# A change to a kernel

A Trainium2 kernel in Tile. Each change is traced through the code before it is run; then its result is given, and at the end why.

## The inputs

From the reference program:

~~~python
kernel_name = 'mk_gnn_preln_d1_gnn_r8_1a4c0d'
_drawn_inputs = setup_inputs
def setup_inputs(seed: int=0):
    np.random.seed(seed)
    _w = jnp.asarray
    def _rec_inputs():
        import jax
        import jax.numpy as jnp
        _gk = jax.random.key(seed)
        x = -0.0005121 + 1.001 * jax.random.normal(jax.random.fold_in(_gk, 1), (6250, 64), jnp.float32)
        _s = jax.random.randint(jax.random.fold_in(_gk, 2), (100000,), 0, 6250, jnp.int32)
        _d = jax.random.randint(jax.random.fold_in(_gk, 3), (100000,), 0, 6250, jnp.int32)
        _loop = jnp.arange(6250, dtype=jnp.int32)
        src = jnp.concatenate([_s, _d, _loop])
        dst = jnp.concatenate([_d, _s, _loop])
        _o = jnp.argsort(dst, stable=True)
        src = src[_o]
        dst = dst[_o]
        edge_attr_64 = -8.16379e-05 + 0.999858 * jax.random.normal(jax.random.fold_in(_gk, 12), (206250, 64), jnp.float32)
        return (x, src, dst, edge_attr_64)
    x, src, dst, edge_attr_64 = _rec_inputs()
    def _L0_gnn_setup():
        import jax, jax.numpy as jnp
        import numpy as np
        N_NODES = 6250
        N_EDGES = 200000
        HID = 64
        key = jax.random.key(seed)
        ks = jax.random.split(key, 8)
        node_feat = jax.random.normal(ks[0], (N_NODES, HID), dtype=jnp.float32)
        edge_feat = jax.random.normal(ks[1], (N_EDGES, HID), dtype=jnp.float32)
        src = jax.random.randint(ks[2], (N_EDGES,), 0, N_NODES, dtype=jnp.int32)
        dst = jax.random.randint(ks[3], (N_EDGES,), 0, N_NODES, dtype=jnp.int32)
        s1 = 1.0 / np.sqrt(HID)
        s2 = 1.0 / np.sqrt(2 * HID)
        W1 = jax.random.uniform(ks[4], (HID, 2 * HID), jnp.float32, -s1, s1)
        b1 = jax.random.uniform(ks[5], (2 * HID,), jnp.float32, -s1, s1)
        W2 = jax.random.uniform(ks[6], (2 * HID, HID), jnp.float32, -s2, s2)
        b2 = jax.random.uniform(ks[7], (HID,), jnp.float32, -s2, s2)
        return {'node_feat': node_feat, 'edge_feat': edge_feat, 'src': src, 'dst': dst, 'W1': W1, 'b1': b1, 'W2': W2, 'b2': b2}
    _L0_gnn_all = _L0_gnn_setup()
    _L0_gnn_in = {k: v for k, v in _L0_gnn_all.items() if k in ('W1', 'b1', 'W2', 'b2')}
    del _L0_gnn_all
    return {'x': x, 'src': src, 'dst': dst, 'edge_attr_64': edge_attr_64, 'L0_gnn_W1': _L0_gnn_in['W1'], 'L0_gnn_b1': _L0_gnn_in['b1'], 'L0_gnn_W2': _L0_gnn_in['W2'], 'L0_gnn_b2': _L0_gnn_in['b2']}
def setup_inputs(seed=0):
    import zlib
    import numpy as np
    out = dict(_drawn_inputs(seed))
    spreads = {}
    factors = {'L0_gnn_b1': 7.07, 'L0_gnn_b2': 3.761}
    for name, (base, spread) in spreads.items():
        noise = np.random.default_rng([zlib.crc32(name.encode()), seed]).standard_normal(out[name].shape)
        drawn = base * np.exp(spread * noise) if base else spread * noise
        out[name] = jnp.asarray(drawn.astype(out[name].dtype))
    for name, factor in factors.items():
        out[name] = (out[name] * factor).astype(out[name].dtype)
    return out
~~~

## The kernel

This version passes the check below. Parts that the changes do not touch are left out, as marked.

~~~python
import struct
from contextlib import ExitStack
import concourse.bass as bass
import concourse.tile as tile
from concourse import mybir
from concourse.bass import ds
from concourse.masks import make_identity
from concourse._compat import with_exitstack
F32 = mybir.dt.float32
BF16 = mybir.dt.bfloat16
I32 = mybir.dt.int32
I16 = mybir.dt.int16
U8 = mybir.dt.uint8
F8 = mybir.dt.float8e5
F32R = mybir.dt.float32r
AF = mybir.ActivationFunctionType
OP = mybir.AluOpType
AX = mybir.AxisListType
PSUM = bass.MemoryType.PSUM
P = 128
N = 6250
E = 206250
D = 64
HID = 128
EPS = 1e-5
NP = 126
J = 8
G = -(-E // (P * J))
GN = 256
GB = 2
W = 42
CN = 42
JQ = 4
JP = 3
CT = JQ * JP
CE = CT * P
CQ = JP * P
QS = (0, 9, 20, 24)
WQ = 18
QP = 32
assert WQ <= QP and JQ * QP == 128 and QS[-1] + WQ == CN
WR = 64
WR_BITS = 6
ACOLS = N + W + WR
GP = 20
GA = G - GP
EA = GA * P * J
JL = 4
assert (E - (G - 1) * P * J) <= P * JL and J % JL == 0
HI = 49
LO_BITS = 7
DST_BITS = 13
V = 3
SLOTS = 127
NX = 14
BT = 84
BN = V * BT
NW = 23
SB = 3
ST = 6
STEPS = BT // ST
FRESH = 8
SC = ST * V
TURNS = (13, 8, 3)
# ... lines 65 to 76 stand in the diff
TAKE = 0
PLACE = 3
GROUPS = (1, 3)
LAST_GROUPS = (1, 5)
LAYERS = {11: 2, 5: 2}
BY_VECTOR = 24
BTL = 56
PAIR = 2 * ST
WPC = 64
TILES = (NW - 1) * BT + BTL
NWIN = TILES - NX
NS = NWIN * V
IC = -(-NWIN // P)
PC = -(-IC // 2)
FAR = 16383
NC = NS // CN
CV = CN // V
assert NC * CN == NS and BN % CN == 0 and CV * V == CN and NX == CV
RC = P // JQ
NT = -(-NC // RC)
L1 = 256
NR = GN * P * J // L1 // P
Q1 = 64
QA = Q1 + P
assert Q1 % 32 == 0 and Q1 + 96 <= GA < QA
DUMP = N + 2
A8 = 8
WS = 4
WL = 2
WE = 4
MARK = 0x4300
DIGIT_BITS = 0x4200
ONE = 0x3c
TOP = 0x60
HOTS = 3
ROWS = 2
EB = 36
HT = 18
R = 7 * EB
assert EB % HT == 0 and HT % ST == 0 and 32 * WS == P and 32 * WL >= HI and STEPS % 2 == 0 and FRESH % 2 == 0
HEAD_US = 1.7
STEP_US = 1.04
GATHER_US = 1.3
WORDS_US = 1.7
LAND_US = 4.0
NEED_P = N - 31 * GP - 6
OPENING_US = 8.0
QUIET_GATHERS = 7
def four_bytes(byte):
    return struct.unpack("<f", bytes([byte] * 4))[0]
@with_exitstack
def gnn_kernel(ctx: ExitStack, tc: tile.TileContext, x, src_t, dst_t, dst_g, edge, w1, b1, w2, b2, out):
    nc = tc.nc
    start = [b * BN - (NX * V if b > SB else 0) for b in range(NW)] + [NS]
    while start[-1] < N:
        start.append(min(start[-1] + BN, N))
    NB = len(start) - 1
    pairs = [(start[b + 1] - start[b]) // 2 for b in range(NB)]
# ... lines 135 to 139 left out
    def block_of(n):
        b = min(n // STEPS, NW - 1)
        return b, n - b * STEPS
    consts = ctx.enter_context(tc.tile_pool(name="consts", bufs=1))
    dram = ctx.enter_context(tc.tile_pool(name="dram", bufs=1, space=bass.MemoryType.DRAM))
    ps = ctx.enter_context(tc.tile_pool(name="ps", bufs=2, space=PSUM))
    work = ctx.enter_context(tc.tile_pool(name="work", bufs=2))
# ... lines 147 to 152 left out
    kq = consts.tile([P, 2, R, 2, 2], BF16, name="kq")
    kv = consts.tile([P, R, 2, 2], BF16, name="kv")
    hotb = consts.tile([P, HOTS, HT, (WS + WL) * A8], I32, name="hotb")
    late = ctx.enter_context(tc.tile_pool(name="late", bufs=1))
# ... lines 157 to 162 left out
    src = pr.tile([P, GA * J], I32, name="src")
# ... lines 164 to 167 left out
    firstp_i = pr.tile([1, GP + GA % 2], I32, name="firstp_i")
    nc.scalar.dma_start(firstp_i.rearrange("o (q h k) -> o q h k", h=2, k=1),
                        dst_g[GA // 2:G // 2, :, 0:1].unsqueeze(0))
# ... lines 171 to 173 left out
    def load_x(k, queue):
        h0, h1 = thirds[k]
        h1 = min(h1, HI - 1)
        queue.dma_start(xl[:, h0:h1, :], x[h0 * P:h1 * P, :].rearrange("(h l) d -> l h d", l=P))
# ... lines 178 to 182 left out
    starts = small.tile([1, NT * RC], F32, name="starts")
    nc.vector.memset(starts, 0.0)
    ones = consts.tile([P, P], F32, name="ones")
    nc.vector.memset(ones, 1.0)
# ... lines 187 to 220 left out
    for k, of in enumerate((1.0 - W, 0.5, WQ - 0.5)):
        nc.gpsimd.memset(edge_w[:, k:k + 1], of)
    needed = small.tile([1, GP], F32, name="needed")
    nc.gpsimd.iota(needed, pattern=[[31, GP]], base=NEED_P, channel_multiplier=0,
                   allow_small_or_imprecise_dtypes=True)
# ... lines 226 to 229 left out
    row_n = pr.tile([1, RC, JQ], F32, name="row_n")
    for q in range(JQ):
        nc.gpsimd.iota(row_n[:, :, q], pattern=[[CN, RC]], base=QS[q], channel_multiplier=0,
# ... lines 233 to 263 left out
    pf = ps.tile([P, IC], F32, tag="po", name="pf", bufs=1)
# ... lines 265 to 267 left out
    bank = ps.tile([P, 512], F32, name="bank", bufs=1)
# ... lines 269 to 273 left out
    middle = small.tile([P, IC], F32, name="middle")
    nc.vector.tensor_scalar(middle, row, float(L1), float(L1 // 2), op0=OP.mult, op1=OP.add)
    nhalf = small.tile([P, IC], F32, name="nhalf")
    nc.vector.tensor_scalar(nhalf, nfirst, -1.0, 0.5, op0=OP.mult, op1=OP.add)
    inside = small.tile([P, PC + 1], F32, name="inside")
    nc.vector.memset(inside, 0.0)
    begins = small.tile([P, NC], F32, name="begins")
    nc.vector.tensor_scalar(begins_i, begins_i, P - 1, None, op0=OP.bitwise_and)
    nc.vector.tensor_scalar(begins, begins_i, 0, None, op0=OP.is_equal)
    identb = consts.tile([P, P], BF16, name="identb")
    nc.vector.tensor_copy(identb, ident)
    def gather(rows, source, index, op=OP.bypass):
        nc.gpsimd.indirect_dma_start(out=rows, out_offset=None, in_=source,
                                     in_offset=bass.IndirectOffsetOnAxis(ap=index, axis=0), compute_op=op)
    limit = small.tile([P, IC], F32, name="limit")
    nc.gpsimd.memset(limit[:, :4], float(Q1 * P * J))
    nc.gpsimd.memset(limit[:, 4:], float(EA))
    first = small.tile([P, IC, 2], F32, name="first")
    first_i = small.tile([P, IC], I32, name="first_i")
    rows_of = {}
    def fetch_row(i):
        at = rows_at + i * L1 if i < 11 else squares_at + (i - 11) * L1
        rows_of[i] = agg[:, at:at + L1].bitcast(I32)
        gather(rows_of[i], dst_g.rearrange("q h (r k) -> (q h r) k", k=L1), row_i[:, i:i + 1])
    def seek(i0, n):
        for i in range(i0, i0 + n):
            nc.scalar.activation(agg[:, junk_at:junk_at + L1 // 2].bitcast(BF16), rows_of[i], AF.Sign,
                                 bias=nhalf[:, i:i + 1], accum_out=first[:, i, 1:2])
    def place(i0, n):
        to = first[:, i0:i0 + n, 0]
        nc.vector.scalar_tensor_tensor(to, first[:, i0:i0 + n, 1], -0.5, middle[:, i0:i0 + n],
                                       op0=OP.mult, op1=OP.add)
        nc.vector.tensor_tensor(first_i[:, i0:i0 + n], to, limit[:, i0:i0 + n], op=OP.min)
    rel = consts.tile([P, NT * RC, JQ, JP], BF16, name="rel")
    dst_p = consts.tile([P, GP, J], I32, name="dst_p")
    rel_p = dst_p.bitcast(F32)
    base_i = consts.tile([1, GP], I32, name="base_i")
    row2 = small.tile([P, GP], F32, name="row2")
    starts_i = small.tile([1, NC], I32, name="starts_i")
    cols = small.tile([P, NT + 1], F32, name="cols")
    cols_i = small.tile([P, NT], I32, name="cols_i")
    known = {}
    def chunk_starts(c0, c1, tag="po", bufs=1):
        px = ps.tile([P, GN], F32, tag=tag, name="pstart", bufs=bufs)
        for i in range(IC):
            a, z = max(-(-i * P // CV), c0), min(-(-(i + 1) * P // CV), c1)
            if a < z:
                nc.tensor.matmul(px[:1, a - c0:z - c0], first[:, i, 0:1], begins[:, a:z], start=True, stop=True)
        known["s", c0] = px
    def chunk_rows(c0, c1):
        px = known.pop(("s", c0))
        s = starts[:, c0:c1]
        nc.vector.tensor_scalar(s, px[:1, :c1 - c0], float(G * P * J - CE), None, op0=OP.min)
        nc.vector.tensor_copy(starts_i[:, c0:c1], s)
    def chunk_quarters(t0, t1):
        n = (t1 - t0) * RC
        assert n <= JP * RC
        quarters = late.tile([P, JP * RC, JQ], F32, tag="dstq", bufs=2, name="quarters")[0:1, :n]
# ... lines 332 to 346 stand in the diff
        nc.vector.tensor_scalar(cols[:, t0:t1], px[:, t0:t1], -float(CN), float(CN * EA), op0=OP.mult, op1=OP.add)
        if t0 == 0:
            nc.vector.tensor_copy(cols[:, NT:], px[:, NT:])
    pvs = {}
    dsts = {}
    def fetch_dst(t):
        dsts[t] = late.tile([P, CQ], I32, tag="dstq", bufs=2, name="dstq")
        gather(dsts[t], dst_g.rearrange("q h (k o) -> (q h k) o", o=1), cols_i[:, t:t + 1])
    def chunk_nodes(t):
        dst = dsts.pop(t)
        relq = dst.bitcast(F32)
        nc.vector.tensor_scalar(relq, dst, cols[:, NT:], float(CN * RC * t), op0=OP.subtract, op1=OP.subtract)
        nc.vector.scalar_tensor_tensor(relq, iota_q, cols[:, t:t + 1], relq, op0=OP.subtract, op1=OP.max)
        known["n", t] = relq
    def chunk_turn(t):
        relq = known.pop(("n", t)).rearrange("r (p k) -> r k p", k=JP)
        pt = ps.tile([P, JP, P], F32, tag="po", name="pdst", bufs=1)
        for k in range(JP):
            nc.tensor.transpose(pt[:, k, :], relq[:, k, :], ident)
        nc.scalar.activation(rel[:, t * RC:(t + 1) * RC].rearrange("p c q k -> p (c q) k"),
                             pt.rearrange("p k r -> p r k"), AF.Copy)
    feats = {}
    bases = {}
    units = []
    for b in range(NW):
        c0 = start[b] // CN
        c1 = c0 + nodes(b) // CN
        units += [(b, c, min(c1 - c, GB), i) for i, c in enumerate(range(c0, c1, GB))]
    assert sum(unit[2] for unit in units) == NC
    of_block = [[u for u, unit in enumerate(units) if unit[0] == b] for b in range(NW)]
    first_edges = {}
    def load_chunk(u, k):
        if u >= len(units):
            return
        _, c, n, _ = units[u]
        if k == 0:
            first_edges[u] = nc.values_load_multi_w_load_instructions(
                starts_i[0:1, c:c + n], engines=[mybir.EngineType.SP], min_val=0, max_val=G * P * J - CE,
                skip_runtime_bounds_check_because="sums of edges before, at most that by a min")[1]
            feats[u] = {}
        if k < n:
            feats[u][k] = work.tile([P, CT, D], F32, name="feat", bufs=FEATS)
            nc.sync.dma_start(feats[u][k].rearrange("p (q k) d -> p q (k d)", q=JQ),
                              edge[ds(first_edges[u][k], CE), :].rearrange("(q p k) d -> p q (k d)", p=P, k=JP))
    def load(u):
        for k in range(GB):
            load_chunk(u, k)
    hot_of = {}
    by_node = {}
    def chunk_hot(u):
        _, c, n, _ = units[u]
        hot_of[u] = work.tile([P, GB, CT, WQ], F32, tag="hotf", name="hotf")
        nc.vector.tensor_tensor(hot_of[u][:, :n].rearrange("p c j w -> p (c j) w"),
                                rel[:, c:c + n].rearrange("p c q k -> p (c q k)").unsqueeze(2)
                                .to_broadcast([P, n * CT, WQ]),
                                iota[:, :WQ].unsqueeze(1).to_broadcast([P, n * CT, WQ]), op=OP.is_equal)
    def chunk_sum(u, c):
        _, _, n, i = units[u]
        at = (i * GB + c) * D
# ... lines 406 to 412 left out
    def take_sums(b):
# ... lines 414 to 438 left out
    def add_sums():
        for g, pa in to_add:
            done_at[g] = max(made)
            to = agg[:, ds(bases.pop(g), W)]
# ... lines 443 to 445 left out
    def group_hot(g):
        n = tiles_of(g)
        hot_g[g] = spare["hotp"][g % GB]
        nc.vector.tensor_tensor(hot_g[g][:, :n], rel_p[:, g - GA, :n].unsqueeze(2).to_broadcast([P, n, W]),
                                iota[:, :W].unsqueeze(1).to_broadcast([P, n, W]), op=OP.is_equal)
    def sum_group(g, tiles):
        b = g % GB
        pa = bank[:, 512 - GB * W:].rearrange("p (b w) -> p b w", b=GB)[:, b, :]
        hot = hot_g.pop(g)
# ... lines 455 to 460 left out
        to_add.append((g, sum_p))
    def read_bases(g, n):
        got = nc.values_load_multi_w_load_instructions(
            base_i[0:1, g - GA:g - GA + n], engines=[mybir.EngineType.DVE], min_val=0, max_val=N - 1,
# ... lines 465 to 481 left out
    def norm_var(k):
        h0, h1 = thirds[k]
        nc.vector.tensor_reduce(var[:, h0:h1], squares.pop(k), AX.X, OP.add)
# ... lines 485 to 493 left out
    def norm_h(k):
        h0, h1 = thirds[k]
        nc.vector.scalar_tensor_tensor(xh[:, h0:h1], xh[:, h0:h1], 0.0, wide(rs, h0, h1), op0=OP.max, op1=OP.mult)
        nc.sync.dma_start(table.rearrange("(l h) d -> l h d", l=P)[:, h0:h1, :], xh[:, h0:h1])
# ... lines 498 to 500 left out
        at = squares_at + 4 * L1 + h0 * D
# ... lines 502 to 505 left out
    def split_lower(k):
        h0, h1 = thirds[k]
        nc.vector.tensor_tensor(h2[:, h0:h1, D:], xh[:, h0:h1], uppers.pop(k), op=OP.subtract)
# ... lines 509 to 517 left out
    parts = [(0, Q1), (Q1, GA)]
    srcf = src.bitcast(F32)
    pts = {}
    def src_turn(k):
        a, z = parts[k]
        nc.scalar.activation(srcf[:, a * J:z * J], src[:, a * J:z * J], AF.Copy)
        pts[k] = ps.tile([P, J, P], F32, tag="pc", name="psrc")
# ... lines 525 to 539 left out
    nc.sync.dma_start(src[:, Q1 * J:], src_t[:, Q1 * J:GA * J])
# ... lines 541 to 546 left out
    nc.vector.tensor_copy(firstp, firstp_i[:, GA % 2:])
    pe = ps.tile([P, GP], F32, tag="po", name="pe", bufs=1)
    nc.tensor.matmul(pe, ones[0:1, :], firstp, start=True, stop=True)
    seek(0, 2)
    norm_var(0)
    place(0, 2)
    norm_center(2)
    norm_var(1)
    seek(2, 2)
# ... lines 556 to 558 left out
    seek(4, 3)
# ... lines 560 to 570 left out
    nc.sync.dma_start(src_p, src_t[:, GA * J:])
    nc.sync.dma_start(dst_p, dst_t.rearrange("p (g j) -> p g j", j=J)[:, GA:, :])
    for e in range(J // JL):
        part, of = slice(e * P * JL // J, (e + 1) * P * JL // J), slice((G - 1) * J + e * JL, (G - 1) * J + (e + 1) * JL)
        nc.sync.dma_start(src_p[part, (GP - 1) * J:(GP - 1) * J + JL], src_t[:P * JL // J, of])
        nc.sync.dma_start(dst_p[part, GP - 1, :JL], dst_t[:P * JL // J, of])
# ... lines 577 to 585 left out
    def fetch_words(i0, n, p, index):
        words_of[i0] = late.tile([P, 2, P], I32, name="words", bufs=2)
        for i in range(n):
            gather(words_of[i0][:p, i, :], packed_1[:, :] if i0 < 4 else packed[:, :], index[i])
    def fetch_pair(i0):
        n = min(2, IC - i0)
        fetch_words(i0, n, P, [first_i[:, i:i + 1] for i in range(i0, i0 + n)])
    unpacked = {}
    def unpack(i0, n, p, base, checked):
        words = words_of.pop(i0)[:p, :n]
        code = late.tile([P, 3, 2, 2, P], I16, name="code")
# ... lines 597 to 627 left out
    def turn_keys(i, p):
        code = unpacked[i]
        pk = ps.tile([P, 512], F32, tag="pv", name="pk").rearrange("s (q i k) -> s q i k", q=2, k=2)
# ... lines 631 to 634 left out
    def turn_values(i, p):
        code = unpacked.pop(i)
        pw = ps.tile([P, 512], F32, tag="po", name="pw", bufs=1)[:, :2 * P].rearrange("s (i k) -> s i k", k=2)
# ... lines 638 to 640 left out
    def in_ring(cols):
        for a, z, col in cols:
            while a < z:
                n = min(z - a, R - col % R)
                yield a, n, col % R
                a, col = a + n, col + n
    def key_copies(i, q, cols):
        pk = turned["k", i] if q == 0 else turned.pop(("k", i))
        for a, n, at in in_ring(cols):
# ... lines 650 to 653 left out
    def value_powers(i, cols):
        pw = turned.pop(("v", i))
        for a, n, at in in_ring(cols):
# ... lines 657 to 667 left out
        n = min(2, IC - i0)
        return unpack(i0, n, P, nfirst[:, i0:i0 + n], min(P, NWIN - i0 * P) if n == 1 else P)
    SX = (SB + 1) * BT - NX
    def columns(i):
        a, z = i * P, min(i * P + P, NWIN)
        mid = min(max(SX, a), z)
        return [(u - a, v - a, u + o) for u, v, o in ((a, mid, 0), (mid, z, NX)) if u < v]
    second_n = consts.tile([1, NX], I32, name="second_n")
    second_b = small.tile([NX, 1], F32, name="second_b")
    flags = {}
    def second_ends():
        ends = small.tile([P, IC + 1], F32, name="ends")
        nc.vector.memset(ends[:, IC:], float(EA))
        nc.vector.tensor_scalar(ends[:, :IC], first[:, :, 0], float(EA), None, op0=OP.min)
        pn = ps.tile([P, IC], F32, tag="po", name="pnext", bufs=1)
        nc.tensor.matmul(pn, shift[:, P:], ends[:, :IC], start=True, stop=False)
        nc.tensor.matmul(pn, shift[:, :P], ends[:, 1:], start=False, stop=True)
        flags["ends"], flags["next"] = ends, pn
    def second_flags():
        ends, pn = flags["ends"], flags.pop("next")
        flag = small.tile([P, IC], BF16, name="flag")
        nc.vector.scalar_tensor_tensor(flag, pn, -float(SLOTS), ends[:, :IC], op0=OP.add, op1=OP.is_gt)
        flags["flag"] = flag
    def second_ranks():
        flag = flags["flag"]
        prk = ps.tile([P, IC], F32, tag="po", name="prk", bufs=1)
        nc.tensor.matmul(prk, below, flag, start=True, stop=False)
        for i in range(IC - 1):
            nc.tensor.matmul(prk[:, i + 1:], onesb, flag[:, i:i + 1].to_broadcast([P, IC - 1 - i]),
                             start=False, stop=(i == IC - 2))
        flags["rank"] = prk
    def second_picks():
        flag, ends, prk = flags["flag"], flags["ends"], flags.pop("rank")
        fl = small.tile([P, 4, IC], F32, name="fl")
        rank, one = fl[:, 0, :], fl[:, 1, :]
        of = fl[:, 2:4, :].rearrange("p a i -> p i a")
        nc.vector.tensor_scalar(of[:, :, 0], nfirst, float(V), None, op0=OP.add)
        nc.vector.tensor_scalar(of[:, :, 1], ends[:, :IC], float(SLOTS), float(EA), op0=OP.add, op1=OP.min)
        nc.vector.tensor_scalar(one, nfirst, float(DUMP), None, op0=OP.subtract)
        nc.vector.scalar_tensor_tensor(rank, prk, 1.0, flag, op0=OP.add, op1=OP.mult)
        pick = late.tile([P, IC, NX], F32, tag="part", name="pick")
        nc.vector.tensor_tensor(pick, rank.unsqueeze(2).to_broadcast([P, IC, NX]),
                                iota[:, 1:NX + 1].unsqueeze(1).to_broadcast([P, IC, NX]), op=OP.is_equal)
        flags["pick"], flags["of"], flags["one"] = pick, of, one
    def second_words():
        pick, of, one = flags["pick"], flags["of"], flags["one"]
        pxn = ps.tile([P, 2 + NX], F32, tag="po", name="pxn", bufs=1)
        px, pn = pxn[:, :2], pxn[:, 2:]
        for i in range(IC):
            nc.tensor.matmul(px[:NX, :], pick[:, i, :], of[:, i, :], start=(i == 0), stop=(i == IC - 1))
        for i in range(IC):
            nc.tensor.matmul(pn[:1, :], one[:, i:i + 1], pick[:, i, :], start=(i == 0), stop=(i == IC - 1))
        flags["found"] = px, pn
    def second_found():
        px, pn = flags.pop("found")
        second_i = small.tile([NX, 1], I32, name="second_i")
        nc.vector.tensor_copy(second_i, px[:NX, 1:2])
        nc.vector.tensor_scalar(second_b, px[:NX, 0:1], float(V), None, op0=OP.subtract)
# ... lines 726 to 732 stand in the diff
    found = small.tile([1, 5], F32, name="found")
    def outside(k):
        over = ps.tile([P, 512], F32, tag="po", name="over", bufs=1)[:, :GP * J]
        nc.scalar.activation(over, rel_p.rearrange("p g j -> p (g j)"), AF.Relu, scale=1.0 if k else -1.0,
                             bias=edge_w[:, 0:1] if k else 0.0, accum_out=bad[:, k:k + 1])
    def inside_rel(n):
        part, k = divmod(n, 2)
        m = NC * CT // RP
        a = rel[:, :NC].rearrange("p c q k -> p (c q k)")[:, part * m:(part + 1) * m]
        over = ps.tile([P, 512], F32, tag="po", name="over", bufs=1)[:, :m]
        nc.scalar.activation(over, a, AF.Sign, scale=-1.0 if k else 1.0, bias=edge_w[:, 1 + k:2 + k],
                             accum_out=bad[:, 2 + n:3 + n])
    def limits():
        nc.vector.tensor_reduce(sums_of[:, 0:1], bad[:, :2], AX.X, OP.add)
        nc.vector.tensor_reduce(sums_of[:, 1:2], inside, AX.X, OP.add)
        nc.vector.tensor_reduce(sums_of[:, 2:3], bad[:, 2:], AX.X, OP.add)
        nc.vector.tensor_tensor(needed, row2[0:1, :], needed, op=OP.is_lt)
        nc.vector.tensor_reduce(found[:, 3:4], needed, AX.X, OP.max)
        pb = ps.tile([P, 3], F32, tag="po", name="pb", bufs=1)
        nc.tensor.matmul(pb, ones, sums_of, start=True, stop=True)
        known["b"] = pb
    odd_i = small.tile([1, 1], I32, name="odd_i")
    def limits_found():
        pb = known.pop("b")
        nc.vector.tensor_scalar(found[:, 0:1], pb[:1, 0:1], 0.0, None, op0=OP.is_gt)
        nc.vector.tensor_scalar(found[:, 1:2], pb[:1, 1:2], float(EA), None, op0=OP.not_equal)
        nc.vector.tensor_scalar(found[:, 2:3], pb[:1, 2:3], 2.0 * EA, None, op0=OP.not_equal)
        nc.vector.tensor_reduce(found[:, 4:5], found[:, :4], AX.X, OP.add)
        nc.vector.tensor_copy(odd_i, found[:, 4:5])
    made = [0, 0]
    NSTEP = -(-TILES // PAIR) * 2
    codes = {}
    hots = {}
    AHEAD = 2
    def encode(k):
        c, n = k * EB % R, min(EB, TILES - k * EB)
        at = work.tile([P, EB, 2, A8], BF16, name="at", bufs=1)
        of = work.tile([P, EB, 2, WE], BF16, name="of", bufs=1)
        for to, iota_k, m, key in ((at, iota_a, A8, kq[:, 0]), (of, iota_w, WE, kq[:, 1])):
            nc.vector.tensor_tensor(
                to[:, :n].rearrange("s i k (m o) -> s (i k) m o", o=2),
                iota_k.rearrange("s (m o) -> s m o", o=2).unsqueeze(1).to_broadcast([P, 2 * n, m // 2, 2]),
                key[:, c:c + n].rearrange("s i k o -> s (i k) o").unsqueeze(2).to_broadcast([P, 2 * n, m // 2, 2]),
                op=OP.is_equal)
        pairs_of = of[:, :n].rearrange("s i k (m o) -> s (i k) m o", o=2)
        nc.vector.tensor_tensor(pairs_of, pairs_of, kv[:, c:c + n].rearrange("s i k o -> s (i k) o").unsqueeze(2)
                                .to_broadcast([P, 2 * n, WE // 2, 2]), op=OP.mult)
        codes[k] = at, of
    def rows_of_tiles(j):
        if j * HT >= TILES:
            return
        at, of = codes[j * HT // EB]
        o, n = j * HT % EB, min(HT, TILES - j * HT)
        hot = hotb[:, j % HOTS]
        for k, c, m in ((0, 0, WS), (1, WS * A8, WL)):
            nc.vector.tensor_tensor(
                hot[:SLOTS, :n, c:c + m * A8].rearrange("s i (w a) -> s i w a", a=A8),
                at[:SLOTS, o:o + n, k].unsqueeze(2).to_broadcast([SLOTS, n, m, A8]),
                of[:SLOTS, o:o + n, k, :m].unsqueeze(3).to_broadcast([SLOTS, n, m, A8]), op=OP.mult)
        hots[j] = hot.bitcast(F8)
    def count(n):
        t0 = (n - 1) * ST
        m = min(PAIR, TILES - t0)
        pc = ps.tile([P, 1024], F32, tag="pc", name="pc")
        for j in range(m):
            hot = hots[(t0 + j) // HT][:, (t0 + j) % HT]
            nc.tensor.matmul(pc[:, j * WPC:j * WPC + HI], hot[:, :P], hot[:, P:P + HI], start=True, stop=True)
        b, s = block_of(n - 1)
        own = HI - (BY_VECTOR if n == NSTEP - 1 else 0)
        of = pc.bitcast(U8).rearrange("p (m h k) -> p h m k", h=WPC, k=4)
        for u, v, c in ring_runs(b, s * SC, s * SC + m * V):
            to = ring[:, :, c:c + v - u].rearrange("p h (m k) -> p h m k", k=V)
            u, v = u // V - s * ST, v // V - s * ST
            cuts = [0, PART[3], own] if s == STEPS - 2 else [0, own]
            for h0, h1 in zip(cuts, cuts[1:]):
                nc.scalar.activation(to[:, h0:h1], of[:, h0:h1, u:v, :V], AF.Copy)
            if own < HI:
                nc.vector.tensor_copy(to[:, own:], of[:, own:HI, u:v, :V])
    def products(b, a, z):
        if a == 0:
            pvs[b] = ps.tile([P, 512], F32, tag="pv", name="pv")[:, :columns_of_block(b)]
# ... lines 814 to 816 left out
    after = consts.tile([P, HI * D], F32, tag="x", name="after")
    XB = 4
    spare = {}
    at = [0]
# ... lines 821 to 830 left out
    tail = cut(NX * V)
    hids.append(spare["by_node"][:, :BN])
    hots_p = [cut(J * W) for _ in range(GB)]
    hids.append(hots_p[0][:, :BN])
    spare["hotp"] = [a.rearrange("p (j w) -> p j w", j=J) for a in hots_p]
    SECONDS = [(SB + 1) * STEPS + FRESH + 1 + 4 * k for k in range(-(-NX // 2))]
    def add_products(b):
        pv = pvs.pop(b)
# ... lines 839 to 845 left out
        if b == SB:
            for a, z, c in at_columns(b, n, n + NX * V):
                nc.vector.tensor_copy(tail[:, a - n:z - n], pv[:, c:c + z - a])
    def add_seconds(k):
        n = min(2, NX - k)
        node = nc.values_load_multi_w_load_instructions(
            second_n[0:1, k:k + n], engines=[mybir.EngineType.DVE], min_val=0, max_val=DUMP,
            skip_runtime_bounds_check_because="sums of a node's number and 0, at most DUMP by a min")[1]
# ... lines 854 to 857 left out
        b0, b1, slot = kept[g]
        assert all(b in stored for k in range(g) if kept[k][2] == slot for b in range(*kept[k][:2]))
# ... lines 860 to 870 left out
        b0, b1, slot = kept[g]
# ... lines 872 to 878 left out
    def mlp_hidden(b, k=0):
        n = start[b + 1] - start[b]
        made[b >= NW] = start[b + 1]
        ph = ps.tile([P, BN], F32, tag="pc" if k else "po", name="ph", bufs=2 if k else 1)
# ... lines 883 to 885 left out
    def mlp_product(b, k=0):
        hid = outs[b]
        po = ps.tile([P, 2, D], F32, tag="pc" if k else "po", name="po", bufs=2 if k else 1)
        for k in range(2):
            nc.tensor.matmul(po[:pairs[b], k, :], hid[:, k:2 * pairs[b]:2], w2s, start=True, stop=True)
        outs[b] = po
    def mlp_add(b):
        assert b in biased
        y = xs_of[b][:pairs[b]]
        nc.vector.tensor_tensor(y, outs.pop(b)[:pairs[b]], y, op=OP.add)
    def mlp_store(b):
        stored.add(b)
        nc.sync.dma_start(out[start[b]:start[b + 1], :].rearrange("(p k) d -> p k d", k=2), xs_of[b][:pairs[b]])
    parts_of = {}
    rows_of_h = {}
    def load_h(g):
        parts_of[g] = work.tile([P, J, D], F32, name="pfeat", bufs=ROWS)
        n = tiles_of(g)
        rows = edge[g * P * J:g * P * J + P * n, :].rearrange("(p e j) d -> e p (j d)", e=J // n, j=n)
        for e in range(J // n):
            nc.sync.dma_start(parts_of[g][e * P * n // J:(e + 1) * P * n // J, :n].rearrange("p j d -> p (j d)"),
                              rows[e])
    queue = []
    pool = [0.0]
    def fetch_h(g):
        if g >= G:
            return
        rows_of_h[g] = work.tile([P, J, D], F32, name="hrows", bufs=ROWS)
        for j in range(tiles_of(g)):
            queue.append((GATHER_US, lambda j=j: gather(
                rows_of_h[g][:, j, :], table[:, :], src_p[:, (g - GA) * J + j:(g - GA) * J + j + 1])))
        queue.append((0.0, lambda: fetched.setdefault(g, pool[0])))
    fetched = {}
    left = [1e9]
    def pool_until(us):
        while queue and pool[0] <= us and (left[0] > 0 or queue[0][0] == 0.0):
            cost, f = queue.pop(0)
            pool[0] += cost
            left[0] -= cost > 0.0
            f()
    def open_gathers(b):
        nc.gpsimd.tensor_copy(root[0:1], by_node[b][0:1, 0:1])
        left[0] = QUIET_GATHERS
        pool[0] = max(pool[0], clock((b + 1) * STEPS) + LAND_US)
    def add_rows(g):
        n = tiles_of(g)
        to = parts_of[g][:, :n]
        nc.vector.tensor_tensor(to, to, rows_of_h.pop(g)[:, :n], op=OP.add)
        fetch_h(g + ROWS)
    def features_h(g):
        read_bases(g, 1)
        sum_group(g, parts_of.pop(g))
        if g + ROWS < G:
            load_h(g + ROWS)
    fetch_pair(0)
    for g in range(GA, GA + 2):
        load_h(g)
    for i in range(7, IC):
        fetch_row(i)
    norm_scale()
    for f in unpack_pair(0):
        f()
    turn(0, P, columns(0))
    place(2, 5)
    src_merge(1)
# ... lines 951 to 964 stand in the diff
        src_hi = late.tile([P, GP * J], I32, tag="part", name="src_hi")
# ... lines 966 to 979 stand in the diff
        90: [lambda: chunk_quarters(2, NT)],
        93: [lambda: chunk_columns(2, NT)],
        95: [lambda: chunk_index(2, NT)],
        100: [lambda: outside(0), lambda: outside(1)],
        (NW - 1) * STEPS + 8: [limits],
        (NW - 1) * STEPS + 9: [limits_found],
    }
    for k, n in enumerate(CLEARS):
        before.setdefault(n, []).append(lambda k=k: clear(k, len(CLEARS)))
    for n in range(2 * RP):
        before.setdefault(106 + 14 * n, []).append(lambda n=n: inside_rel(n))
    for k in range(3):
        before.setdefault(SPLITS[k], []).append(lambda k=k: split_upper(k))
        before.setdefault(SPLITS[k] + 1, []).append(lambda k=k: split_lower(k))
    for n, f in zip(SECOND, (second_ends, second_flags, second_ranks, second_picks, second_words, second_found, second_fetch)):
        before.setdefault(n, []).append(f)
    def deadline(c):
        return c // EB * EB // ST - EB // ST + AHEAD - 1
    turns = {}
    tops = {}
    def encoded(n):
        return ((n - AHEAD) * ST // EB + 2) * EB
    def unpack_later(n, f):
        fs = []
        before.setdefault(n, []).append(lambda: fs.extend(f()))
        for k in range(4):
            before.setdefault(n + k, []).append(lambda k=k: fs[k]())
    def turn_later(n, i, p, cols):
        for k, f in TURN:
            (turns if f in "kv" else tops).setdefault(n + k, []).append(
                {"k": lambda: turn_keys(i, p), "v": lambda: turn_values(i, p), "0": lambda: key_copies(i, 0, cols),
# ... lines 1011 to 1017 stand in the diff
            before.setdefault(max(n - k - 16, 3), []).append(lambda i=i: i > 2 and queue.insert(
                0, (WORDS_US * 2, lambda: fetch_pair(i))))
# ... lines 1020 to 1026 stand in the diff
    for t in range(1, NT):
        n = 78 + 14 * t
        before.setdefault(n, []).append(lambda t=t: t > 1 and queue.insert(0, (GATHER_US, lambda: fetch_dst(t))))
        n = 33 if t == 1 else 87 + 14 * t
        before.setdefault(n, []).append(lambda t=t: chunk_nodes(t))
        before.setdefault(n + 2 + (t > 1), []).append(lambda t=t: chunk_turn(t))
    def clock(n):
        return n * HEAD_US if n < STEPS else STEPS * HEAD_US + (n - STEPS) * STEP_US
    for g in range(len(kept)):
        n = 40 + 4 * g if g < 2 else 94 if kept[g][2] == 2 else XB * g * STEPS + 10
        before.setdefault(n, []).append(lambda g=g: residual(g))
        before.setdefault(min(n + 12, NSTEP - 1), []).append(lambda g=g: add_b2(g))
    ready = []
    queued = set()
    later = {}
    def at_step(step, f, *a):
        later.setdefault(step, []).append(lambda: f(*a))
    def mlp(m, n, late):
        for k, f in zip((0, late, late + 1, late + 2), (mlp_hidden, mlp_product, mlp_add, mlp_store)):
            at_step(n + k, f, m)
    for b in range(NW):
        n = b * STEPS
        for u, at_c, at_h in zip(of_block[b], FIRST_CHUNKS if b == 0 else CHUNKS if b < NW - 1 else LAST_CHUNKS,
                                 FIRST_HOT_AT if b == 0 else HOT_AT if b < NW - 1 else LAST_HOT_AT):
            at_step(n + at_h, chunk_hot, u)
# ... lines 1052 to 1059 stand in the diff
    def add_later(n):
        upto = h_next
        def f():
            add_sums()
            for m in range(NW + 1, NB):
                if (start[m + 1] + 30) * (E / N) <= upto * P * J and m not in queued:
                    queued.add(m)
                    ready.append(m)
        at_step(n, f)
    assert len(PART) == FRESH + 1
    for n in range(NSTEP):
        b, s = block_of(n)
        for f in tops.get(n, []) + before.get(n, []):
            f()
        if n % 2:
            count(n)
        if n % (HT // ST) == 0:
            rows_of_tiles(n // (HT // ST) + 1)
        if n % (EB // ST) == AHEAD and n // (EB // ST) * EB + EB < TILES:
            encode(n // (EB // ST) + 1)
        if b and 1 <= s < FRESH:
            products(b - 1, PART[s], PART[s + 1])
        if b and s == FRESH:
            add_products(b - 1)
            if b - 1 > SB:
                ready.append(b - 1)
        if n in SECONDS:
            k = SECONDS.index(n)
            add_seconds(2 * k)
            if 2 * k + 2 >= NX:
                ready[:0] = range(SB + 1)
        if s in LAYERS and ready:
            mlp(ready.pop(0), n, LAYERS[s])
        for f in later.pop(n, []) + turns.pop(n, []):
            f()
        if n >= 3:
            if added in parts_of and fetched.get(added, 1e9) + LAND_US <= clock(n):
                add_rows(added)
                added += 1
            if s in (GROUPS if b < NW - 1 else LAST_GROUPS) and h_next < added:
                group_hot(h_next)
                at_step(n + 2, features_h, h_next)
                h_next += 1
                add_later(n + 5)
            if n == 3:
                pool[0] = clock(n - 1) + OPENING_US
            pool_until(clock(n) + LAND_US)
    left[0] = 1e9
    pool_until(2 * NSTEP * STEP_US)
    for n in sorted(later):
        for f in later[n]:
            f()
    add_sums()
    b = NW - 1
    take_sums(b)
    ends = [m for m in range(NW + 1, NB) if m not in queued and
            (start[m + 1] + 30) * (E / N) <= h_next * P * J] + ready
    queued.update(ends)
# ... lines 1118 to 1123 left out
    for g in range(added, min(h_next + ROWS, G)):
        add_rows(g)
        pool_until(1e9)
    def last_group(g):
# ... lines 1128 to 1131 left out
        if g + ROWS < G:
            add_rows(g + ROWS)
# ... lines 1134 to 1141 left out
    pieces.append(add_sums)
# ... lines 1143 to 1154 left out
    for g in range(GA, G):
        assert done_at[g] <= 31 * (g - GA) + NEED_P, (g, done_at[g], 31 * (g - GA) + NEED_P)
    order.__exit__(None, None, None)
    odd = nc.values_load(odd_i, min_val=0, max_val=4)
    with tc.If(odd > 0):
# ... lines 1160 to 1163 left out
        dst4 = [work.tile([P, P * J // 2], I32, tag="feat", bufs=FEATS, name="dst4") for _ in range(4)]
# ... lines 1165 to 1167 left out
        for which in (OP.min, OP.max):
# ... lines 1169 to 1171 left out
            diag2 = work.tile([P, P, 2], F32, tag="pfeat", bufs=ROWS, name="diag2")
            nc.vector.tensor_tensor(diag2, ident.unsqueeze(2).to_broadcast([P, P, 2]),
                                    top[:, :, 0].unsqueeze(1).to_broadcast([P, P, 2]), op=OP.mult)
            pe2 = ps.tile([P, GN], F32, tag="po", name="pe2", bufs=1)
            nc.tensor.matmul(pe2, ones, diag2.rearrange("p q h -> p (q h)"), start=True, stop=True)
# ... lines 1177 to 1182 left out
        with tc.For_i(0, G, 1) as g:
            feat = work.tile([P, J, D], F32, tag="pfeat", bufs=ROWS, name="feat2")
            hsrc = work.tile([P, J, D], F32, tag="hrows", bufs=ROWS, name="hsrc")
# ... lines 1186 to 1201 left out
            with tc.For_i(0, more, 1) as w:
                hot = work.tile([P, J, WR], F32, tag="hrows", bufs=ROWS, name="hotr")
# ... lines 1204 to 1206 left out
                pr2 = ps.tile([D, WR], F32, tag="po", name="pr2", bufs=1)
# ... lines 1208 to 1219 left out
def kernel(x, src, dst, edge_attr_64, L0_gnn_W1, L0_gnn_b1, L0_gnn_W2, L0_gnn_b2):
# ... lines 1221 to 1244 left out
    args = [nc.dram_tensor(f"in_{k}", a.shape, mybir.dt.from_np(a.dtype), kind="ExternalInput").ap()
            for k, a in arrays.items()]
    args.append(nc.dram_tensor("out_y", (N, D), F32, kind="ExternalOutput").ap())
# ... lines 1248 to 1251 left out
~~~

## The check

Each version is built for the chip and then run in the instruction-level simulator with its race detector on. The run must end, and the outputs must be finite and agree with the reference within bounds. A version can fail by a data race, a semaphore race, a deadlock, NaN or inf, wrong values, a read of memory that it has not written, or a refusal by the build. The simulator fills memory that was never written with NaN and refuses most reads of bytes that still belong to an earlier tile. Tile gives a tile its slot at its first write; tiles of one tag take their slots in the order in which the code first writes them, while other ready work may be reordered; a deadlock over slots is found when the kernel is built.

## Change 1, to the kernel above

~~~diff
--- before.py
+++ after.py
@@ -65,12 +65,13 @@
 TURN = ((0, "k"), (1, "0"), (2, "1"), (2, "v"), (3, "p"))
 SPLITS = (9, 10, 11)
 CLEARS = (61, 47, 33, 19, 17)
-SECOND = (10, 11, 12, 13, 14, 15, 16)
+SECOND = (10, 11, 12, 13, 14, 15, 15)
 PART = (0, 0, 12, 12, 24, 24, 36, 36, HI)
 CHUNKS = ((9, 9), (11, 11), (13, 13))
 FEATS = 6
-FIRST_CHUNKS = ((13, 13), (14, 14), (14, 14))
-FIRST_HOT_AT = (11, 12, 14)
+FIRST_CHUNKS = ((12, 12), (14, 14), (15, 15))
+FIRST_HOT_AT = (10, 12, 14)
+FIRST_TAKE = 2
 LAST_CHUNKS = ((5, 5), (9, 9))
 HOT_AT = (3, 6, 10)
 LAST_HOT_AT = (3, 6)
@@ -332,15 +333,17 @@
         nc.vector.tensor_tensor(quarters, starts[:, t0 * RC:t1 * RC].unsqueeze(2).to_broadcast([1, n, JQ]),
                                 row_e.unsqueeze(1).to_broadcast([1, n, JQ]), op=OP.add)
         known["q", t0] = quarters
-    def chunk_columns(t0, t1, tag="po", bufs=1):
-        px = ps.tile([P, NT + 1], F32, tag=tag, name="pcols", bufs=bufs)
+    def chunk_column(px, t, of):
+        nc.tensor.matmul(px[:, t:t + 1], of.rearrange("o c q -> o (c q)"), ones[0:1, 0:1], start=True, stop=True)
+    def chunk_columns(t0, t1):
+        if ("t", t0) not in known:
+            known["t", t0] = ps.tile([P, NT + 1], F32, tag="po", name="pcols", bufs=1)
         quarters = known.pop(("q", t0))
-        rows = [(t, quarters[:, (t - t0) * RC:(t - t0 + 1) * RC, :]) for t in range(t0, t1)]
-        if t0 == 0:
-            rows.append((NT, row_n))
-        for t, of in rows:
-            nc.tensor.matmul(px[:, t:t + 1], of.rearrange("o c q -> o (c q)"), ones[0:1, 0:1], start=True, stop=True)
-        known["t", t0] = px
+        for t in range(t0, t1):
+            chunk_column(known["t", t0], t, quarters[:, (t - t0) * RC:(t - t0 + 1) * RC, :])
+    def chunk_numbers():
+        known["t", 0] = ps.tile([P, NT + 1], F32, tag="po", name="pcols", bufs=1)
+        chunk_column(known["t", 0], NT, row_n)
     def chunk_index(t0, t1):
         px = known.pop(("t", t0))
         nc.vector.tensor_copy(cols_i[:, t0:t1], px[:, t0:t1])
@@ -726,7 +729,8 @@
         nc.vector.tensor_scalar(second_n, pn[:1, :], float(DUMP), float(DUMP), op0=OP.add, op1=OP.min)
         flags["i"] = second_i
     def second_fetch():
-        queue.insert(0, (WORDS_US / 2, lambda: fetch_words(2 * PC, 1, NX, [flags.pop("i")[:, :]])))
+        pool[0] += WORDS_US / 2
+        fetch_words(2 * PC, 1, NX, [flags.pop("i")[:, :]])
     RP = 4
     bad = small.tile([P, 2 + 2 * RP], F32, name="bad")
     sums_of = small.tile([P, 3], F32, name="sums_of")
@@ -951,14 +955,12 @@
     everything = packed.rearrange("(q k) o -> q (k o)", k=P * J)
     nc.sync.dma_start(everything[Q1:], dstn[:, 1])
     nc.sync.dma_start(everything[:Q1], dstn[:Q1, 0])
-    fetch_pair(2)
     chunk_starts(0, 2 * RC, "pc", 2)
     encode(0)
     rows_of_tiles(0)
     chunk_rows(0, 2 * RC)
     chunk_quarters(0, 2)
-    chunk_columns(0, 2, "pc", 2)
-    seek(7, 4)
+    chunk_numbers()
     pools[0].__exit__(None, None, None)
     ring = ctx.enter_context(pools[1]).tile([P, HI, (STEPS + FRESH) * SC], F32R, name="ring")
     def first_loads():
@@ -966,14 +968,16 @@
         table_rows(src_p, src_hi)
         load(0)
     before = {
-        1: [lambda: norm_h(0), lambda: chunk_index(0, 2), lambda: fetch_dst(0), lambda: fetch_dst(1)],
-        2: [lambda: norm_h(1), lambda: norm_h(2), lambda: [fetch_h(g) for g in range(GA, GA + ROWS)]],
-        3: [first_loads, lambda: seek(11, 2)],
+        1: [lambda: norm_h(0)],
+        2: [lambda: chunk_columns(0, 2), lambda: chunk_index(0, 2), lambda: fetch_dst(0), lambda: fetch_dst(1),
+            lambda: fetch_pair(2), lambda: norm_h(1), lambda: norm_h(2), lambda: [fetch_h(g) for g in range(GA, GA + ROWS)]],
+        3: [first_loads],
         4: [lambda: load(1)],
-        5: [lambda: seek(13, IC - 13), lambda: load(2)],
-        6: [lambda: place(7, IC - 7)],
-        8: [lambda: chunk_nodes(0)],
-        9: [lambda: chunk_turn(0)],
+        5: [lambda: seek(7, 3), lambda: load(2)],
+        6: [lambda: chunk_nodes(0)],
+        7: [lambda: chunk_turn(0), lambda: seek(10, 2)],
+        8: [lambda: seek(12, IC - 12)],
+        9: [lambda: place(7, IC - 7)],
         16: [find_groups],
         87: [lambda: chunk_starts(2 * RC, NC)],
         89: [lambda: chunk_rows(2 * RC, NC)],
@@ -1011,7 +1015,7 @@
                  "1": lambda: key_copies(i, 1, cols), "p": lambda: value_powers(i, cols)}[f])
     for i in range(1, IC):
         c0, c1 = columns(i)[0][2], columns(i)[-1][2] + columns(i)[-1][1] - columns(i)[-1][0]
-        n = min((n for n in range(deadline(c0) + 1 - TURN[-1][0]) if n % STEPS in (TURNS if i > 2 else (2,)) and c1 - R <= encoded(n)),
+        n = min((n for n in range(deadline(c0) + 1 - TURN[-1][0]) if n % STEPS in (TURNS if i > 2 else (5 * (i - 1),)) and c1 - R <= encoded(n)),
                 key=lambda n: (i > 2 and TURNS.index(n % STEPS), -n))
         if i > 1 and i % 2 == 0:
             k = 9 if i > 2 else 4
@@ -1020,7 +1024,7 @@
             unpack_later(n - k, lambda i=i: unpack_pair(i))
         assert n <= (NW - 1) * STEPS + 7
         turn_later(n, i, P, columns(i))
-    n = 23
+    n = 26
     assert n + TURN[-1][0] <= deadline(SX)
     unpack_later(n - 4, lambda: unpack(2 * PC, 1, NX, second_b, NX))
     turn_later(n, 2 * PC, NX, [(0, NX, SX)])
@@ -1052,8 +1056,8 @@
             for c in range(units[u][2]):
                 at_step(n + at_c[c], chunk_sum, u, c)
         if b < NW - 1:
-            at_step(n + STEPS + TAKE, take_sums, b)
-            at_step(n + STEPS + TAKE, open_gathers, b)
+            at_step(n + STEPS + (TAKE if b else FIRST_TAKE), take_sums, b)
+            at_step(n + STEPS + (TAKE if b else FIRST_TAKE), open_gathers, b)
             for u in of_block[b]:
                 at_step(n + STEPS + PLACE, chunk_place, u)
     h_next = added = GA
~~~

### Trace

1. The diff, in order.
 - Constants: `SECOND` ends at 15 instead of 16. `FIRST_CHUNKS` and `FIRST_HOT_AT` move, and `FIRST_TAKE = 2` is new.
 - `chunk_columns` is split. `chunk_numbers` opens `pcols` on PSUM tag "po" (bufs 1, formerly "pc") and fills column NT from `row_n`.
 - `second_fetch` gathers at once instead of through `queue`.
 - Setup loses `fetch_pair(2)`, `seek(7, 4)` and the column matmuls.
 - `before` moves columns, index, `fetch_dst`, `fetch_pair(2)`, the seeks, `place`, `chunk_nodes(0)` and `chunk_turn(0)`.
 - The turns of i=1 and i=2 use residues 0 and 5. The second window's turn goes from 23 to 26.
 - `take_sums` and `open_gathers` for b=0 move to STEPS+2.

2. Does `row_n` outlive its pool? It is `pr.tile([1, RC, JQ])`, and `pools[0].__exit__` closes a setup pool just before `ring` is opened. `chunk_numbers()` is issued before that exit, so its read comes first in program order. The later `chunk_columns` reads only `quarters` (pool `late`) and `ones` (consts). The setup call `chunk_quarters(0, 2)`, which reads `row_e`, also stays before the exit. This closes.

3. PSUM contents of `pcols`. `chunk_numbers` writes column NT=5 with start=True. At step 2, columns 0 and 1 are written, also with start=True. The Trainium skill's PSUM page says `first_mm` clears bits, not data, so column 5 keeps its values. Nothing accumulates onto it afterwards. `chunk_index(0, 2)` reads columns 0, 1 and `px[:, NT:]`, all written over 32*4 = 128 rows. Columns 2 to 4 are not read. For t0=2, `("t", 2)` is not in `known`, so a new tile is made, and NT is read only when t0 == 0.

4. Does "po" with one buffer deadlock? `pcols` lives from setup to step 2's `before`. Between them, step 0 runs `turn_keys(1)` on "pv", step 1 runs key copies and `norm_h(0)`, and `count(1)` uses "pc". None of these takes "po". `turn_values(1)` sits in `turns[2]`, after the `before` list of step 2 has read `pcols`. Its reader `value_powers` is in `tops[3]`. The `chunk_turn(0)` tile at 7 is read in the same call. The second chain is pnext 10 to 11, prk 12 to 13, pxn 14 to 15, with no printed "po" user in between. No cycle.

5. Tag "dstq", two slots. `quarters` takes one in setup, `fetch_dst(0)` the second, and `fetch_dst(1)` needs the slot of `quarters`. Its last reader is `chunk_columns(0, 2)`, first in step 2's list, ahead of both fetches. `cols_i` is written by `chunk_index` before the fetches. Closes by list order.

6. Tag "words", two slots: w0 in setup, w2 at step 2, w16 at step 15. w0 is consumed by `unpack_pair(0)` in setup, so w16 finds a slot. The indices of w2, `first_i[:, 2:4]`, come from `place(2, 5)` in setup. For w16, `second_found` and `second_fetch` are both at 15, and the zip appends found first, so `flags["i"]` exists. Its unpack starts at 22.

7. Turn steps by hand: STEPS=14, R=252, TILES=22*84+56=1904, NWIN=1890, IC=15, SX=322.
 - i=1: c0=128, deadline 108//6-6+1=13, range(11), residue 0 gives n=0. c1-R=4 and encoded(0)=36, allowed. `unpacked[1]` comes from pair 0. The wrap overwrites ring columns 0..3 after `encode(0)`. The copies finish at 3, well before `encode(3)` at 14 first needs column 128.
 - i=2: c0=256, c1=336+62=398, deadline 42-6+1=37, range(35), so 5, 19, 33. c1-R=146. encoded(5)=72 and encoded(19)=144 fail, encoded(33)=252 holds. n=33, and the values end at 36. `encode(7)` at 38 reads column 252 onward, so 256 is ready.
 - Second window: n=26, ending 29 <= deadline(322)=43. Ring columns 70..83 are overwritten from step 27; `encode(1)` at 2 and `encode(2)` at 8 have read them.
 - i=3 still takes 55.

8. Does the single `code` buffer clash? The second window unpacks at 22..25 and its last read is `turn_values` at 28. Pair 2 unpacks at 29..32, with its first turn at 33 and i=3's values at 57. Pair 4 turns at 69 and unpacks at 60. The lifetimes do not cross. At 33 (s=5), `pk` takes "pv" while one product tile is open; there are two slots, and the copies at 34 and 35 release it.

9. Moved seeks: 7..9 at step 5, 10..11 at 7, 12..14 at 8, which covers 7 to IC-1. `place(7, 8)` at 9 follows, and `second_ends` at 10 reads all of `first`. The rows lie in `agg`. The printed writers of those areas are `clear`, earliest at 17, and the splits, earliest at 9, so the rows are intact in program order. `chunk_starts(0, 64)` needs i up to 6 only, since i=7 gives a=ceil(896/14)=64. Row 7 is not needed in setup.

10. First block's sums. `chunk_nodes(0)` at 6 and `chunk_turn(0)` at 7 write `rel` before `chunk_hot(0)` at 10. Hots are at 10, 12, 14 and sums at 12, 14, 15. The third `hotf` tile takes the first's slot, whose sum was issued at 12. `take_sums(0)` at 16 follows the last sum at 15 and precedes `chunk_place` at 17. The next block's sums begin at 14+9=23, so no sum of block 1 reaches the columns before they are taken. `add_products(0)` is at 22. `open_gathers(0)` follows `take_sums(0)` in the same list, so `by_node[0]` exists. The bodies of `chunk_sum` and `take_sums` are left out.

11. Gather queue and its asserts. `fetch_h` still enqueues at 2 and `pool_until` starts at 3, after `first_loads`. The direct fetch charges `pool[0]` the same WORDS_US/2. The quiet budget now starts two steps later, a small shift against `done_at[g] <= 31*(g-GA)+NEED_P`. The full count depends on left-out lines, and no printed number shows it exceeded.

12. Weighing. Every moved read has its writer earlier in program order, and the slot lifetimes on "po", "dstq", "words", "code" and "hotf" do not cross. The riskiest new access is the "po" `pcols` tile held from setup to step 2, closed by `chunk_index(0, 2)` running before `turns[2]`. What remains is a builder assert or an unseen body. The forecast is a pass.

Verdict before the run: it passes the check (chance of passing: 85 in 100).

### Result

The version passed the check.

## Why change 1 passed

A near version deadlocked:

~~~text
DeadlockException: Deadlock detected!
Tile code_1297 (needed by I-1300, InstTensorScalarPtr from kernel.py::607) is waiting for a slot of tag 'code' (without tag= or offset=, a tile's tag is its name) of pool 'late' (bufs=1); all of that tag's slots are held by code_1125.
Tile feat_1441 (needed by I-1442, InstDMACopy from kernel.py::392) is waiting for a slot of tag 'feat' (without tag= or offset=, a tile's tag is its name) of pool 'work' (bufs=6); all of that tag's slots are held by feat_1054, feat_1068, feat_1109, feat_1123, feat_1175, feat_1189.
If the tiles on a line above must be live at the same time, raise bufs= for their tag or give some of them another tag.
[cut]
~~~

From that version to this one:

~~~diff
--- before.py
+++ after.py
@@ -66,5 +66,5 @@
 SPLITS = (9, 10, 11)
 CLEARS = (61, 47, 33, 19, 17)
-SECOND = (18, 19, 20, 21, 22, 23, 24)
+SECOND = (10, 11, 12, 13, 14, 15, 15)
 PART = (0, 0, 12, 12, 24, 24, 36, 36, HI)
 CHUNKS = ((9, 9), (11, 11), (13, 13))
@@ -730,5 +730,6 @@
         flags["i"] = second_i
     def second_fetch():
-        queue.insert(0, (WORDS_US / 2, lambda: fetch_words(2 * PC, 1, NX, [flags.pop("i")[:, :]])))
+        pool[0] += WORDS_US / 2
+        fetch_words(2 * PC, 1, NX, [flags.pop("i")[:, :]])
     RP = 4
     bad = small.tile([P, 2 + 2 * RP], F32, name="bad")
@@ -973,9 +974,9 @@
         3: [first_loads],
         4: [lambda: load(1)],
-        5: [lambda: seek(7, 2), lambda: load(2)],
-        6: [lambda: seek(9, 2), lambda: chunk_nodes(0)],
-        7: [lambda: chunk_turn(0), lambda: seek(11, 2)],
-        8: [lambda: seek(13, IC - 13)],
-        12: [lambda: place(7, IC - 7)],
+        5: [lambda: seek(7, 3), lambda: load(2)],
+        6: [lambda: chunk_nodes(0)],
+        7: [lambda: chunk_turn(0), lambda: seek(10, 2)],
+        8: [lambda: seek(12, IC - 12)],
+        9: [lambda: place(7, IC - 7)],
         16: [find_groups],
         87: [lambda: chunk_starts(2 * RC, NC)],
@@ -1015,5 +1016,5 @@
     for i in range(1, IC):
         c0, c1 = columns(i)[0][2], columns(i)[-1][2] + columns(i)[-1][1] - columns(i)[-1][0]
-        n = min((n for n in range(deadline(c0) + 1 - TURN[-1][0]) if n % STEPS in (TURNS if i > 2 else (2,)) and c1 - R <= encoded(n)),
+        n = min((n for n in range(deadline(c0) + 1 - TURN[-1][0]) if n % STEPS in (TURNS if i > 2 else (5 * (i - 1),)) and c1 - R <= encoded(n)),
                 key=lambda n: (i > 2 and TURNS.index(n % STEPS), -n))
         if i > 1 and i % 2 == 0:
@@ -1024,5 +1025,5 @@
         assert n <= (NW - 1) * STEPS + 7
         turn_later(n, i, P, columns(i))
-    n = 36
+    n = 26
     assert n + TURN[-1][0] <= deadline(SX)
     unpack_later(n - 4, lambda: unpack(2 * PC, 1, NX, second_b, NX))
~~~

The tightest place is `code`, allocated in `unpack` from pool `late` with bufs=1. One tile serves both members `i` of a pair, so pair 2's tile lives until `turn_values(3)`. Code rule: the window's tile must be finished before that one is first written.

Here `n = 26` unpacks the second window at 22 to 25, and its `turn_values` runs at 28. The residue `5 * (i - 1)` gives i=2 n=33, so pair 2 unpacks from 29 and holds the slot until i=3's values at 57 (i=3 turns at 55). The lifetimes do not cross.

In the near version, residue 2 allows 2, 16 and 30. `encoded(16)` is 144, below the needed 146, so n=30 and pair 2 unpacks from 26. The window, with `n = 36`, unpacks from 32 and turns from 36, inside 26 to 57. The message says `code_1297` waits on `code_1125`. Likely these are the window's and pair 2's tiles, and work queued behind the waiting unpack includes the release at 57. The `feat` wait is likely downstream.

With the turn at 26, residue 2 would still have pair 2's unpack at 26, before the window's last read at 28; the new residue removes that crossing too. `SECOND` ending at 15, `place(7, IC - 7)` at 9 and the direct `fetch_words` make the window's words ready before 22.

The trace in hindsight. The forecast was right. Step 8 decided it: 22 to 25 and 28 for the second window against 29 to 57 for pair 2 on the single `code` slot. Step 7 supplied n=33, 26 and 55, and all recount correctly. Step 12 named `pcols` on "po" as the riskiest access, although the near run broke on `code`, which step 8 had already closed. Step 10's sums and step 11's `done_at` count rested on left-out lines; the pass settles the build asserts and simulator checks for this version, and nothing about the chip.

To carry over. When a change moves an unpack or turn step around a one-buffer tile shared by a pair, compute the chosen steps and compare first write to last read for every user of that tag, including the pair's second member.
